# A change to a kernel

A Trainium2 kernel in raw Bass. Each change is traced through the code before it is run; then its result is given, and at the end why.

## The inputs

From the reference program:

~~~python
kernel_name = 'mk_conv_seq_d2_conv_nchw512_r2_19dfc5'
~~~

The reference program's inputs, by name, type and shape:

~~~text
x: float32 [16, 256, 32, 32]
L0_conv_gn_w: float32 [256]
L0_conv_gn_b: float32 [256]
L0_conv_qkv_w: float32 [768, 256]
L0_conv_qkv_b: float32 [768]
L0_conv_proj_w: float32 [256, 256]
L0_conv_proj_b: float32 [256]
L1_conv_router_w: float32 [8, 256]
L1_conv_router_b: float32 [8]
L1_conv_w1: float32 [8, 64, 256, 1, 1]
L1_conv_w2: float32 [8, 64, 64, 3, 3]
L1_conv_w3: float32 [8, 256, 64, 1, 1]
L1_conv_g1: float32 [64]
L1_conv_b1: float32 [64]
L1_conv_m1: float32 [64]
L1_conv_v1: float32 [64]
L1_conv_g2: float32 [64]
L1_conv_b2: float32 [64]
L1_conv_m2: float32 [64]
L1_conv_v2: float32 [64]
L1_conv_g3: float32 [256]
L1_conv_b3: float32 [256]
L1_conv_m3: float32 [256]
L1_conv_v3: float32 [256]
~~~

## The kernel

This version passes the check below. Parts that the changes do not touch are left out, as marked.

~~~python
from contextlib import ExitStack
import numpy as np
import concourse.bass as bass
from concourse import mybir
F32 = mybir.dt.float32
F32R = mybir.dt.float32r
ALU = mybir.AluOpType
ACT = mybir.ActivationFunctionType
AX = mybir.AxisListType
B, C, H, W = 16, 256, 32, 32
N = H * W
P = 128
CC = C // P
HEADS, D = 4, 64
PAIRS = HEADS // 2
HALF = 512
NH = N // HALF
KT = N // P
QT = HALF // P
BLOCKS = PAIRS * NH
STEPS = BLOCKS * KT
GROUP = 8
SUBSETS = 2 * NH
# ... lines 24 to 26 left out
PW = W + 2
PAD = (H + 2) * PW
TAPS = 6
# ... lines 30 to 55 stand in the diff
        def sb(name, shape, dt=F32):
            return ctx.enter_context(nc.sbuf_tensor(name, shape, dt))
        def pb(name, shape):
            return ctx.enter_context(nc.psum_tensor(name, shape, F32))
        def sem(name):
            return ctx.enter_context(nc.semaphore(name))
# ... lines 62 to 68 left out
        negeye = sb("negeye", [P, P])
# ... lines 70 to 81 left out
        Q1 = sb("Q1", [P, HEADS, N], F32R)
        Q2 = sb("Q2", [P, HEADS, N], F32R)
        K1 = sb("K1", [P, HEADS, N], F32R)
        K2 = sb("K2", [P, HEADS, N], F32R)
        V = sb("V", [P, PAIRS, KT, P])
        v_next = sb("v_next", [P, KT, P])
        prob = sb("prob", [P, PBUF, 2, HALF])
# ... lines 89 to 95 stand in the diff
        hpad = sb("hpad", [P, PAD + 2])
        h2 = sb("h2", [P, HALF])
# ... lines 98 to 105 stand in the diff
        gdev = sb("gdev", [P, CC, SUBSETS])
        gdev2 = sb("gdev2", [P, CC, SUBSETS])
        gvar_in = sb("gvar_in", [P, CC])
# ... lines 109 to 121 left out
        S = pb("S", [P, 2, 2, HALF])
        MS = pb("MS", [P, 2, HALF])
        PV = pb("PV", [P, HALF])
        SB = pb("SB", [P, HALF])
# ... lines 126 to 130 left out
        w_hi_ready = sem("w_hi_ready")
        bn_pow = sem("bn_pow")
        xin_loaded = sem("xin_loaded")
# ... lines 134 to 140 stand in the diff
        pv_done = sem("pv_done")
        add_done = sem("add_done")
        o_saved = sem("o_saved")
        o_norm = sem("o_norm")
# ... lines 145 to 151 stand in the diff
        per_image = {"bias": 1, "row": BLOCKS, "qk": 8, "v": 4, "z": 4, "proj": 4, "gna": 1, "gnb": 1, "router": 1, "conv1": 1, "conv2": 1, "conv3": 4}
        qk_hi = sem("qk_hi")
        qk_lo = sem("qk_lo")
# ... lines 155 to 173 left out
        PAIR_BANKS = [MS[:, :, :], S[:, 0, :, :], S[:, 1, :, :]]
        def in_turn(jobs, all_banks=len(EPILOGUE)):
            turns = []
            for kind, _, f in jobs:
                if kind == "conv2":
                    turns.append((kind, f, turns[-1][2], None))
                else:
                    n = sum(t[0] != "conv2" for t in turns)
                    bank = BANKS[n % (len(BANKS) if n < all_banks else 2)]
                    users = [t for t in turns if t[2] is bank and t[0] != "conv2a"]
# ... lines 184 to 186 left out
        def wait(eng, s, value):
            if not isinstance(value, int) or value > 0:
                eng.wait_ge(s, value)
        def adds_reading(g_image, s):
# ... lines 191 to 213 stand in the diff
            return slice(64 - 64 * a, 128 - 64 * a)
        def px(hf):
            return slice(hf * HALF, hf * HALF + HALF)
        @block.sync
        def _(sp):
            def load_xin(i):
                if not isinstance(i, int) or i > 0:
                    wait(sp, xsplit_ready, 2 * i)
                sp.dma_start(xin[:, :, :], x[i]).then_inc(xin_loaded, 16)
            def load_x2(i):
# ... lines 224 to 230 stand in the diff
                for a in range(2):
                    sp.wait_ge(qk_hi, 2 * (8 * i + f) + a + 1)
                    h = 2 * p + a
                    if kind:
# ... lines 235 to 241 stand in the diff
                for a in range(2):
                    r = 64 - 64 * a
                    sp.dma_start(Q2[r:r + 1, 2 * p + a, px(hf)].bitcast(F32),
                                 mrow[QT * a:QT * a + QT, :].bitcast(F32)).then_inc(rows_loaded, 16)
            def shift_h(i):
                sp.wait_ge(read["conv1"], i + 1)
                sp.dma_start(hpad[64:128, 0:PAD], hpad[0:64, 1:PAD + 1]).then_inc(h_saved, 16)
            def store(i, f):
                oc, hf = f // NH, f % NH
                sp.wait_ge(y_ready, 4 * i + f + 1)
# ... lines 252 to 259 stand in the diff
                            rows(i + di, f)
                        if kind == "conv1":
# ... lines 262 to 271 stand in the diff
            sp.dma_start(w_stage, wqkv).then_inc(wqkv_loaded, 16)
            sp.dma_start(negeye[:, :], neg_eye).then_inc(rest_loaded, 16)
            sp.dma_start(wp[:, :, :], wproj).then_inc(rest_loaded, 16)
            sp.dma_start(wr[:, :, :], wrouter).then_inc(rest_loaded, 16)
            sp.dma_start(rbias[:, :], router_b).then_inc(rest_loaded, 16)
            sp.dma_start(ex[:, :, :], experts).then_inc(rest_loaded, 16)
            for f in range(5):
                dup(0, f)
            sp.wait_ge(consts_set, CONSTS_SET)
# ... lines 281 to 285 left out
            for f in range(4):
                sp.wait_ge(y_stored[f], 16 * B)
        @block.gpsimd
        def _(pool):
# ... lines 290 to 297 left out
            count = 1
            fills = [(ones[:, :], 1.0), (hpad[:, :], 0.0), (mix3[:, :, :], 0.0)]
# ... lines 300 to 303 left out
            for dst, value in fills:
                nc.gpsimd.memset(dst, value).then_inc(consts_set, 1)
                count += 1
                pool.wait_ge(consts_set, count)
            def section(i, first, last):
                for s in range(STEPS):
                    b, j = s // KT, s % KT
                    acc = psum_p[:, b % 2, :, :]
                    if j == 1:
                        wait(pool, filled["z"], BLOCKS * i + b - 1)
                    if j > 0:
                        pool.wait_ge(exp_done, STEPS * i + s + 1)
                        if j > 1:
# ... lines 317 to 323 stand in the diff
        def _(pe):
            def split_mm(dst, wl, xl, pairs):
                k = 0
                for c in range(CC):
                    for w, m in pairs:
                        last = nc.tensor.matmul(dst, wl(w, c), xl(m, c), start=(k == 0), stop=(k == 3 * CC - 1))
                        k += 1
                return last
            def job(kind, i, f, before, bank=SB[:, :], at_end=False):
                for k, bi, bf in before:
                    pe.wait_ge(read[k], done(k, bi, bf))
# ... lines 335 to 354 left out
                elif kind == "z":
                    pe.wait_ge(add_done, adds_reading(i, KT * f + KT - 1))
                    for a in range(2):
                        last = nc.tensor.matmul(bank[own(a), :], ones[:, 0:D], psum_p[:, f % 2, a, :], start=True, stop=True)
                elif kind == "proj":
                    hf, oc = f // CC, f % CC
                    if oc == 0:
                        pe.wait_ge(o_norm, BLOCKS * i + BLOCKS - 1 + hf)
                    for c in range(CC):
# ... lines 364 to 371 stand in the diff
                        for c in range(CC):
                            last = nc.tensor.matmul(bank[:, oc:oc + 1], wp[:, c, oc * P:oc * P + P], vec[:, V_QKVB + 4 + c:V_QKVB + 5 + c],
                                                    start=(c == 0), stop=(c == CC - 1))
                elif kind == "router":
# ... lines 376 to 378 left out
                elif kind == "conv1":
# ... lines 380 to 384 left out
                elif kind in ("conv2a", "conv2"):
# ... lines 386 to 390 left out
                    for tap in (range(3) if kind == "conv2a" else range(3, 6)):
                        dy, dx = tap % 3, 2 * (tap // 3)
                        for hf in range(NH):
                            at = (dy + hf * rows_hf) * PW + dx
                            src = hpad[:, at:at + rows_hf * PW].rearrange("p (r w) -> p r w", w=PW)[:, :, 0:W]
                            last = nc.tensor.matmul(bank[own(hf), :], mix[:, M1 + tap * WID:M1 + tap * WID + WID], src,
                                                    start=(tap == 0), stop=(tap == TAPS - 1))
                elif kind == "conv3":
                    oc, hf = f // NH, f % NH
                    if f == 0:
                        pe.wait_ge(read["conv2"], i + 1)
                        if at_end:
                            pe.wait_ge(mix_rest_ready, 2)
                    last = nc.tensor.matmul(bank, mix3[:, hf, oc * P:oc * P + P], h2[:, :], start=True, stop=True)
# ... lines 405 to 426 stand in the diff
                wait(pe, exp_done, STEPS * i + s - 1)
                for a in range(2):
                    h = 2 * p + a
                    nc.tensor.matmul(S[:, s % 2, a, :], K1[:, h, kt * P:kt * P + P], Q1[:, h, px(hf)], start=True, stop=False)
                    if kt == 0 and a == 0:
                        pe.wait_ge(rows_loaded, 32 * (BLOCKS * i + b + 1))
                    last = nc.tensor.matmul(S[:, s % 2, a, :], K2[:, h, kt * P:kt * P + P], Q2[:, h, px(hf)], start=False, stop=True)
                last.then_inc(s_done, 1)
            def pv(i, s):
                b, kt = s // KT, s % KT
                if s == 0:
                    pe.wait_ge(read["v"], 4 * i + 4)
                if s == KT * NH:
                    pe.wait_ge(v1_loaded, 16 * i + 16)
                if kt == 0:
                    wait(pe, o_saved, BLOCKS * i + b)
                pe.wait_ge(exp_done, STEPS * i + s + 1)
                for a in range(2):
                    last = nc.tensor.matmul(PV[own(a), :], V[:, b // NH, kt, a * D:a * D + D], prob[:, s % PBUF, a, :],
                                            start=(kt == 0), stop=(kt == KT - 1))
                last.then_inc(pv_done, 1)
            pe.wait_ge(norm_loaded, 32)
            turns = in_turn(PROLOGUE, len(BANKS))
# ... lines 450 to 494 stand in the diff
        @block.scalar
        def _(act):
            def exps(i, s):
                before = s - PBUF if s >= PBUF else max(r for r in range(STEPS) if r % PBUF == s % PBUF) - STEPS
                wait(act, pv_done, STEPS * i + before + 1)
                if before >= 0:
                    act.wait_ge(add_done, adds_reading(i, before))
                elif not isinstance(i, int) or i > 0:
                    act.wait_ge(add_done, adds_reading(i - 1, STEPS + before))
                act.wait_ge(s_done, STEPS * i + s + 1)
# ... lines 505 to 512 stand in the diff
                    act.wait_ge(filled["qk"], 8 * i + f + 1)
                    wait(act, qk_lo, 8 * i + f - 1)
                    dst = Q1 if isq else K1
                    col = V_QKVB + (0 if isq else 2) + p
                    nc.scalar.activation(qk_raw[:, f % 2, :], bank, ACT.Identity, bias=vec[:, col:col + 1]).then_inc(read["qk"], 1)
                    act.wait_ge(read["qk"], 8 * i + f + 1)
                    wait(act, s_done, STEPS * (i - 1) + KT * NH * (p + 1))
                    for a in range(2):
                        nc.scalar.activation(dst[own(a), 2 * p + a, px(hf)], qk_raw[own(a), f % 2, :], ACT.Copy).then_inc(qk_hi, 1)
                elif kind == "v":
                    act.wait_ge(filled["v"], 4 * i + f + 1)
                    wait(act, pv_done, STEPS * (i - 1) + KT * NH)
                    wait(act, v1_loaded, 16 * i)
                    src = bank.rearrange("p (t q n) -> p t q n", t=2, q=PAIRS)
                    nc.scalar.activation(V[:, 0, 2 * f:2 * f + 2, :], src[:, :, 0, :], ACT.Copy)
                    nc.scalar.activation(v_next[:, 2 * f:2 * f + 2, :], src[:, :, 1, :], ACT.Copy).then_inc(read["v"], 1)
                elif kind == "z":
                    act.wait_ge(filled["z"], 4 * i + f + 1)
                    wait(act, o_norm, 4 * i + f - 1)
                    nc.scalar.activation(rz[:, f % 2, :], bank, ACT.Copy).then_inc(read["z"], 1)
                elif kind == "router":
                    act.wait_ge(read["router"], i + 1)
                    nc.scalar.activation(rexp[:, :], logit[:, :], ACT.Exp, scale=-1.0).then_inc(rexp_ready, 1)
                elif kind == "conv1":
                    act.wait_ge(filled["conv1"], i + 1)
                    rows_hf = H // NH
                    for hf in range(NH):
                        at = (1 + hf * rows_hf) * PW + 1
                        dst = hpad[0:64, at:at + rows_hf * PW].rearrange("p (r w) -> p r w", w=PW)[:, :, 0:W]
                        src = bank[own(hf), :].rearrange("p (r w) -> p r w", w=W)
                        last = nc.scalar.activation(dst, src, ACT.Relu, bias=bn_c[own(hf), 0:1], scale=bn_s[own(hf), 0:1])
                    last.then_inc(read["conv1"], 1)
                elif kind == "conv2":
                    act.wait_ge(filled["conv2"], i + 1)
                    nc.scalar.activation(h2[:, :], bank, ACT.Relu, bias=bn_c[:, 1:2], scale=bn_s[:, 1:2]).then_inc(read["conv2"], 1)
                elif kind == "conv3":
                    oc = f // NH
                    act.wait_ge(read["conv3"], 4 * i + f + 1)
                    nc.scalar.activation(y[:, f % YBUF, :], y[:, f % YBUF, :], ACT.Relu, bias=bn_c[:, 2 + oc:3 + oc]).then_inc(y_ready, 1)
            def normalise(i, c):
                if c == 0:
                    act.wait_ge(aff, 3 * i + 3)
                    wait(act, filled["qk"], 8 * i)
                nc.scalar.activation(x_hi[:, c, :], xin[:, c, :], ACT.Identity, bias=gbi[:, c:c + 1], scale=gsc[:, c:c + 1])
                nc.scalar.activation(xin[:, c, :], xin[:, c, :], ACT.Identity, bias=gbi[:, c:c + 1],
                                     scale=gsc[:, c:c + 1]).then_inc(xn_ready, 1)
            act.wait_ge(wqkv_loaded, 16)
            nc.scalar.activation(w_hi[:, :, :], w_stage, ACT.Copy).then_inc(w_hi_ready, 1)
            for c in range(CC):
                normalise(0, c)
            for kind, f, bank, _ in in_turn(PROLOGUE, len(BANKS)):
                job(kind, 0, f, bank)
# ... lines 565 to 587 stand in the diff
        def _(dve):
            def stats(i, c):
                dve.wait_ge(xin_loaded, 16 * i + 16)
                for hf in range(NH):
                    last = nc.vector.bn_stats(bst[:, c, 2 * hf:2 * hf + 2, :].rearrange("p s k -> p (s k)"), xin[:, c, px(hf)])
                last.then_inc(stats_ready, 1)
            def affine(i):
                dve.wait_ge(rs_ready, i + 1)
                nc.vector.tensor_tensor(gsc[:, :], grs[:, :], vec[:, V_GNW:V_GNW + CC], ALU.mult).then_inc(aff, 1)
                dve.wait_ge(aff, 3 * i + 1)
                nc.vector.tensor_tensor(gms[:, :], gsum[:, :, 1], gsc[:, :], ALU.mult).then_inc(aff, 1)
                dve.wait_ge(aff, 3 * i + 2)
                nc.vector.tensor_tensor(gbi[:, :], vec[:, V_GNB:V_GNB + CC], gms[:, :], ALU.subtract).then_inc(aff, 1)
            def split_x(i, c):
                dve.wait_ge(xn_ready, 2 * i + c + 1)
                wait(dve, filled["qk"], 8 * i)
# ... lines 604 to 616 stand in the diff
            def job(kind, i, f, bank=SB[:, :]):
                if kind in ("gna", "gnb", "proj", "router", "conv3", "row", "bias"):
                    dve.wait_ge(filled[kind], done(kind, i, f))
                if kind == "gna":
                    nc.vector.reduce_sum(gsum[:, :, :], bank[:, 0:CC * SUBSETS * 3].rearrange("p (c s k) -> p c k s", c=CC, k=3),
                                         AX.X).then_inc(read["gna"], 1)
                    dve.wait_ge(read["gna"], i + 1)
# ... lines 624 to 631 left out
                elif kind == "bias":
                    nc.vector.tensor_tensor(pbias[:, :], bank[:, 0:CC], vec[:, V_PROJB:V_PROJB + CC], ALU.add).then_inc(read["bias"], 1)
                elif kind == "gnb":
                    nc.vector.reduce_sum(gvar_of[:, :], bank[:, 0:CC * SUBSETS].rearrange("p (c s) -> p c s", c=CC),
                                         AX.X).then_inc(read["gnb"], 1)
                    dve.wait_ge(read["gnb"], i + 1)
                    dve.wait_ge(gvar_part, i + 1)
                    nc.vector.tensor_tensor(gvar[:, :], gvar_of[:, :], gvar_in[:, :], ALU.add).then_inc(gvar_ready, 1)
                elif kind == "qk":
                    p, isq, hf = f // 4, f % 4 // 2, f % 2
                    hi = Q1 if isq else K1
                    for a in range(2):
                        h = 2 * p + a
                        dve.wait_ge(qk_hi, 2 * (8 * i + f) + a + 1)
                        dst = Q2[own(a), h, px(hf)] if isq else K1[other(a), h, px(hf)]
                        last = nc.vector.tensor_tensor(dst, qk_raw[own(a), f % 2, :], hi[own(a), h, px(hf)].bitcast(F32), ALU.subtract)
                    last.then_inc(qk_lo, 1)
                elif kind == "proj":
                    hf, oc = f // CC, f % CC
                    dve.wait_ge(x2_loaded, 16 * i + 16)
                    nc.vector.scalar_tensor_tensor(out=x2[:, oc, px(hf)], in0=bank, scalar=pbias[:, oc:oc + 1],
                                                   in1=x2[:, oc, px(hf)], op0=ALU.add, op1=ALU.add,
                                                   accum_out=pool4[:, oc, hf:hf + 1]).then_inc(read["proj"], 1)
                    if f == 3:
                        dve.wait_ge(read["proj"], 4 * i + 4)
# ... lines 657 to 661 left out
                elif kind == "router":
                    nc.vector.scalar_tensor_tensor(out=logit[:, :], in0=bank[:, 0:E], scalar=1.0 / N, in1=rbias[:, :],
                                                   op0=ALU.mult, op1=ALU.add).then_inc(read["router"], 1)
                elif kind == "conv3":
                    oc, hf = f // NH, f % NH
                    if f >= YBUF:
                        wait(dve, y_stored[f - YBUF], 16 * i + 16)
                    else:
                        wait(dve, y_stored[f + YBUF if f + YBUF < 4 else f], 16 * i)
                    nc.vector.scalar_tensor_tensor(out=y[:, f % YBUF, :], in0=bank, scalar=bn_s[:, 2 + oc:3 + oc],
                                                   in1=x2[:, oc, px(hf)], op0=ALU.mult, op1=ALU.add).then_inc(read["conv3"], 1)
            def reciprocal(i, f, part):
                cols = slice(part * HALF // 2, (part + 1) * HALF // 2)
# ... lines 675 to 685 stand in the diff
                nc.vector.tensor_scalar(rden[:, :], rexp[:, :], 1.0, None, ALU.add).then_inc(rw_chain, 1)
                dve.wait_ge(rw_chain, 2 * i + 1)
                nc.vector.reciprocal(rw[:, :], rden[:, :]).then_inc(rw_chain, 1)
                dve.wait_ge(rw_chain, 2 * i + 2)
            def mix_experts(i, e0, e1):
                for e in range(e0, e1):
                    if e == 0:
                        gates(i)
                        wait(dve, filled["conv3"], 4 * i)
                        nc.vector.tensor_scalar(mix[:, :], ex[:, 0, :], rw[:, 0:1], None, ALU.mult).then_inc(mix_chain, 1)
                    else:
                        dve.wait_ge(mix_chain, E * i + e)
                        nc.vector.scalar_tensor_tensor(out=mix[:, :], in0=ex[:, e, :], scalar=rw[:, e:e + 1], in1=mix[:, :],
                                                       op0=ALU.mult, op1=ALU.add).then_inc(mix_chain, 1)
                    if e == E - 1:
                        dve.wait_ge(mix_chain, E * i + E)
                        for hf in range(NH):
                            last = nc.vector.tensor_copy(mix3[own(hf), hf, :], mix[own(hf), M1 + M2:MIX])
                        last.then_inc(mix_ready, 1)
            def mix_last(i):
                gates(i)
                n = E * i
                for c0, c1 in ((0, M1), (M1, M1 + M2), (M1 + M2, MIX)):
                    for e in range(E):
                        if e == 0:
                            if c0 == 0:
                                dve.wait_ge(filled["conv3"], 4 * i)
# ... lines 713 to 733 left out
            for kind, f, bank, _ in turns[:BEFORE_PAIRS]:
                job(kind, 0, f, bank)
                if kind == "gnb":
# ... lines 737 to 739 left out
                    split_x(0, 0)
                    split_x(0, 1)
            dve.wait_ge(bn_pow, 1)
            nc.vector.tensor_tensor(bn_s[:, :], bn_rs[:, :], vec[:, V_G:V_G + 4], ALU.mult).then_inc(dve_set, 1)
            dve.wait_ge(dve_set, 3)
            nc.vector.tensor_tensor(bn_ms[:, :], bn_s[:, :], vec[:, V_M:V_M + 4], ALU.mult).then_inc(dve_set, 1)
# ... lines 746 to 757 stand in the diff
                if n == 8:
                    job("row", 0, 0)
            dve.wait_ge(consts_set, CONSTS_SET)
# ... lines 761 to 801 stand in the diff
_ORDER = ["x", "vecs", "router_b", "wqkv", "wproj", "wrouter", "experts", "neg_eye", "group_avg"]
def _chunks(v):
# ... lines 804 to 844 left out
~~~

## The check

Each version is built for the chip and then run in the instruction-level simulator with its race detector on. The run must end, and the outputs must be finite and agree with the reference within bounds. A version can fail by a data race, a semaphore race, a deadlock, NaN or inf, wrong values, a read of memory that it has not written, or a refusal by the build. The simulator fills memory that was never written with NaN and refuses most reads of bytes that still belong to an earlier tile. The race detector takes semaphore waits and drains, with what follows from them, as order. Queue order serves between TensorE's matmuls and transposes, except in the row-tile case below; on another engine it does not order a compute instruction's write after an earlier compute instruction's read, whatever the distance. It also counts as data races, when nothing orders them, two engines on one PSUM bank and 32-partition quadrant, reads included; two matmuls from different row tiles of one tiling mode into one bank and quadrant; and two Pool instructions in which different Q7 cores both read or both write the same 16 partitions, the cores being counted from each operand's start partition. A wait on an engine's compute instruction covers its earlier compute instructions. Most reads of SBUF or PSUM bytes last written under another tensor's name are refused, padding included.

## Change 1, to the kernel above

~~~diff
--- before.py
+++ after.py
@@ -30,26 +30,30 @@
 M1, M2, M3 = CC * WID, TAPS * WID, C
 MIX = M1 + M2 + M3
 YBUF = 3
-PBUF = 3
+PBUF = 4
 V_GNW, V_GNB, V_QKVB, V_PROJB, V_G, V_B, V_M, V_V = 0, 2, 4, 10, 12, 16, 20, 24
 VECS = 28
-SIDE = {
-    0: [("z", -1, 3)], 1: [("qk", 0, 5), ("proj", -1, 0)], 2: [("qk", 0, 6), ("qk", 0, 7)], 3: [("proj", -1, 1)],
-    4: [None, ("row", 0, 1)], 5: [("proj", -1, 2)], 7: [("proj", -1, 3), ("gna", 1, 0)],
-    8: [("router", -1, 0), ("gnb", 1, 0)], 12: [None, ("row", 0, 2)], 15: [None, ("z", 0, 0)], 16: [("qk", 1, 0)],
-    17: [("qk", 1, 1)], 18: [("qk", 1, 2)], 19: [("qk", 1, 3)], 20: [("conv1", -1, 0)], 21: [("row", 0, 3)],
-    22: [("v", 1, 0), ("v", 1, 1)], 23: [("conv2a", -1, 0)], 24: [("conv2", -1, 0), ("z", 0, 1)],
-    25: [None, ("conv3", -1, 0)], 26: [None, ("z", 0, 2)], 27: [None, ("conv3", -1, 1)], 28: [None, ("v", 1, 2)],
-    29: [("conv3", -1, 2), ("row", 1, 0)], 30: [("v", 1, 3), ("conv3", -1, 3)], 31: [("qk", 1, 4)],
-}
-NORMALISE = {0: (-1, 3), 21: (0, 0), 26: (0, 1), 29: (0, 2)}
+TURNS = STEPS // 2
+MID = {0: [("qk", 0, 5)], 1: [("qk", 0, 7)], 2: [("row", 0, 1)], 3: [("proj", -1, 2)], 4: [("gnb", 1, 0)],
+       5: [("router", -1, 0)], 6: [("row", 0, 2)], 8: [("qk", 1, 0)], 9: [("qk", 1, 2)], 10: [("row", 0, 3)],
+       11: [("v", 1, 1)], 12: [("v", 1, 2)], 13: [("conv3", -1, 0)], 14: [("row", 1, 0), ("conv3", -1, 2)],
+       15: [("qk", 1, 4)]}
+LATE = {0: [("qk", 0, 6)], 1: [("proj", -1, 0)], 2: [("proj", -1, 1)], 3: [("gna", 1, 0)], 4: [("proj", -1, 3)],
+        8: [("qk", 1, 1)], 9: [("qk", 1, 3)], 10: [("v", 1, 0)], 13: [("conv3", -1, 1)], 14: [("conv3", -1, 3)],
+        15: [("v", 1, 3)]}
+HALVES = {0: [("z", -1, 3)], 4: [("z", 0, 0)], 8: [("z", 0, 1)], 11: [("conv1", -1, 0)],
+          12: [("conv2a", -1, 0), ("conv2", -1, 0)], 13: [("z", 0, 2)]}
 PROLOGUE = [("gna", 0, 0), ("gnb", 0, 0)] + [("qk", 0, f) for f in range(4)] + [("v", 0, f) for f in range(4)] + [("qk", 0, 4), ("bias", 0, 0)]
 EPILOGUE = ([("z", 0, 3)] + [("proj", 0, f) for f in range(4)] + [("router", 0, 0), ("conv1", 0, 0),
             ("conv2a", 0, 0), ("conv2", 0, 0)] + [("conv3", 0, f) for f in range(4)])
-FILLS_AHEAD = 6
-FILLS = [3, 3, 2, 2, 0, 3, 3, 2, 3, 1, 2, 3, 1, 1, 1, 1, 2, 2, 3, 2, 2, 0, 3, 2, 3, 3, 1, 3, 1, 2, 3, 1]
-STATS_STEPS, AFFINE_STEP, NORM_STEPS, SPLIT_STEPS = (3, 6), 9, (11, 14), (13, 14)
-MIX_STEPS = {8: 1, 10: 1, 12: 2, 14: 1, 16: 1, 17: 1, 18: 1}
+AHEAD = 4
+FIRST_PAIRS = 8 + AHEAD
+RECIPROCAL_1 = {1: (-1, 3), 5: (0, 0), 10: (0, 1), 14: (0, 2)}
+RECIPROCAL_2 = {2: (-1, 3), 6: (0, 0), 11: (0, 1), 15: (0, 2)}
+NORMALISE = {2: (-1, 3), 6: (0, 0), 11: (0, 1), 15: (0, 2)}
+STATS_0, STATS_1, AFFINE, NORM, SPLIT, RSTD_STEP = 2, 3, 5, 6, 7, 10
+MIX_MID = {6: 1, 11: 1}
+MIX_LATE = {6: 1, 7: 1, 8: 1, 9: 1, 10: 2}
 def build(nc, x, vecs, router_b, wqkv, wproj, wrouter, experts, neg_eye, group_avg, out):
     ctx = ExitStack()
     with ctx:
@@ -89,7 +93,6 @@
         w_stage = prob[:, :, :, :].rearrange("p b a n -> p (b a n)")[:, 0:CC * 3 * C].rearrange("p (c n) -> p c n", c=CC)
         psum_p = sb("psum_p", [P, 2, 2, HALF])
         qk_raw = sb("qk_raw", [P, 2, HALF])
-        o_raw = sb("o_raw", [P, 2, HALF])
         rz = sb("rz", [P, 2, HALF])
         o = sb("o", [P, CC, N])
         x2 = sb("x2", [P, CC, N])
@@ -98,8 +101,7 @@
         y = sb("y", [P, YBUF, HALF])
         mix = sb("mix", [P, MIX])
         mix3 = sb("mix3", [P, NH, C])
-        mx = sb("mx", [P, 2, 2 * QT, NH])
-        mx1 = sb("mx1", [P, 2 * QT])
+        mx = sb("mx", [P, 2, 2 * QT])
         mrow = sb("mrow", [2 * QT, P], F32R)
         bst = sb("bst", [P, CC, SUBSETS, 3])
         gsum = sb("gsum", [P, CC, 3])
@@ -134,7 +136,7 @@
         x2_loaded = sem("x2_loaded")
         v1_loaded = sem("v1_loaded")
         rows_loaded = sem("rows_loaded")
-        dup_loaded = [sem(f"dup{n}_loaded") for n in range(PAIRS)]
+        dup_loaded = [sem(f"dup{f}_loaded") for f in range(8)]
         y_stored = [sem(f"y{f}_stored") for f in range(4)]
         s_done = sem("s_done")
         exp_done = sem("exp_done")
@@ -145,7 +147,6 @@
         rz_ready = sem("rz_ready")
         max_filled = sem("max_filled")
         max_read = sem("max_read")
-        max_ready = sem("max_ready")
         h_saved = sem("h_saved")
         filled = {k: sem(k + "_filled") for k in ("qk", "v", "z", "proj", "gna", "gnb", "router", "conv1", "conv2", "conv3", "row", "bias")}
         read = {k: sem(k + "_read") for k in ("qk", "v", "z", "proj", "gna", "gnb", "router", "conv1", "conv2", "conv3", "row", "bias")}
@@ -191,23 +192,21 @@
             return g_image * (STEPS - BLOCKS) + (s // KT) * (KT - 1) + max(1, s % KT)
         def done(kind, i, f):
             return per_image[kind] * i + f + 1
-        def jobs_of(s, first, last):
-            gone = {-1} if first else set()
-            gone |= {1} if last else set()
-            return [j for j in SIDE.get(s, []) if j and j[1] not in gone]
+        def jobs_of(place, t, first, last):
+            return [j for j in place.get(t, []) if not (first and j[1] < 0) and not (last and j[1] > 0)]
+        def all_jobs(t, first, last):
+            return jobs_of(MID, t, first, last) + jobs_of(LATE, t, first, last) + jobs_of(HALVES, t, first, last)
+        def in_range(di, first, last):
+            return not (first and di < 0) and not (last and di > 0)
         def sections(eng, section):
             section(0, True, False)
             section(1, False, False)
             with eng.Fori(2, B - 1) as i:
                 section(i, False, False)
             section(B - 1, False, True)
-        def is_second(s, job):
-            return SIDE[s].index(job) == 1
-        def fills_at(i, s, last):
-            first_fill = 16 + FILLS_AHEAD + sum(FILLS[:s])
-            fills = [divmod(n, 16) for n in range(first_fill, first_fill + FILLS[s])]
-            return [(i + b // BLOCKS, b % BLOCKS, m) for b, m in fills if not (last and b >= BLOCKS)]
-        FIRST_PAIRS = (16 + FILLS_AHEAD) // 2
+        def fill_at(i, n, last):
+            b, m = divmod(n + 8 + AHEAD, 8)
+            return None if last and b >= BLOCKS else (i + b // BLOCKS, b % BLOCKS, m)
         def own(a):
             return slice(64 * a, 64 * a + 64)
         def other(a):
@@ -224,7 +223,8 @@
                 wait(sp, read["conv3"], 4 * i)
                 sp.dma_start(x2[:, :, :], x[i]).then_inc(x2_loaded, 16)
             def load_v1(i):
-                sp.wait_ge(pv_done, STEPS * i + 1)
+                wait(sp, pv_done, STEPS * i)
+                sp.wait_ge(read["v"], 4 * i + 4)
                 sp.dma_start(V[:, 1, :, :], v_next[:, :, :]).then_inc(v1_loaded, 16)
             def dup(i, f):
                 p, kind, hf = f // 4, f % 4 // 2, f % 2
@@ -235,7 +235,7 @@
                         src, dst = Q1[own(a), h, px(hf)], Q1[other(a), h, px(hf)]
                     else:
                         src, dst = K1[own(a), h, px(hf)], K2[own(a), h, px(hf)]
-                    sp.dma_start(dst.bitcast(F32), src.bitcast(F32)).then_inc(dup_loaded[p], 16)
+                    sp.dma_start(dst.bitcast(F32), src.bitcast(F32)).then_inc(dup_loaded[f], 16)
             def rows(i, b):
                 p, hf = b // NH, b % NH
                 sp.wait_ge(read["row"], BLOCKS * i + b + 1)
@@ -252,8 +252,10 @@
                 sp.dma_start(out[i, :, oc, px(hf)], y[:, f % YBUF, :]).then_inc(y_stored[f], 16)
             def section(i, first, last):
                 load_v1(i)
-                for s in range(STEPS):
-                    for kind, di, f in jobs_of(s, first, last):
+                if not last:
+                    load_xin(i + 1)
+                for t in range(TURNS):
+                    for kind, di, f in all_jobs(t, first, last):
                         if kind == "qk":
                             dup(i + di, f)
                         if kind == "row":
@@ -262,10 +264,7 @@
                             shift_h(i + di)
                         if kind == "conv3":
                             store(i + di, f)
-                    if s == STEPS - 1:
-                        load_x2(i)
-                    if s == 0 and not last:
-                        load_xin(i + 1)
+                load_x2(i)
             load_xin(0)
             sp.dma_start(vec[:, :], vecs).then_inc(norm_loaded, 16)
             sp.dma_start(gavg[:, :], group_avg).then_inc(norm_loaded, 16)
@@ -317,7 +316,7 @@
                             pool.wait_ge(add_done, adds_reading(i, s) - 1)
                         first_in = prob[:, (s - 1) % PBUF, :, :] if j == 1 else acc
                         nc.gpsimd.tensor_tensor(acc, first_in, prob[:, s % PBUF, :, :], ALU.add).then_inc(add_done, 1)
-                    if s == AFFINE_STEP - 1 and not last:
+                    if s == RSTD_STEP and not last:
                         rstd(i + 1)
             sections(pool, section)
         @block.tensor
@@ -364,8 +363,8 @@
                         last = nc.tensor.matmul(bank, wp[:, c, oc * P:oc * P + P], o[:, c, px(hf)],
                                                 start=(c == 0), stop=(c == CC - 1))
                 elif kind == "row":
-                    pe.wait_ge(max_ready, BLOCKS * i + f + 1)
-                    last = nc.tensor.matmul(bank[0:2 * QT, 0:P], mx1[:, :], negeye[:, :], start=True, stop=True)
+                    pe.wait_ge(max_read, 8 * (BLOCKS * i + f + 1))
+                    last = nc.tensor.matmul(bank[0:2 * QT, 0:P], mx[:, f % 2, :], negeye[:, :], start=True, stop=True)
                 elif kind == "bias":
                     pe.wait_ge(rest_loaded, 16 * 5)
                     for oc in range(CC):
@@ -405,22 +404,25 @@
                 if kind != "conv2a":
                     last.then_inc(filled[kind], 1)
             def max_fill(i, b, m):
-                p, hf, a, t, nh = b // NH, b % NH, m // (2 * QT), m // 2 % QT, m % 2
-                h = 2 * p + a
+                p, hf = b // NH, b % NH
+                h = 2 * p + m // QT
                 if m == 0:
-                    pe.wait_ge(qk_lo, 8 * i + 4 * p + 4)
-                    pe.wait_ge(dup_loaded[p], 32 * 4 * (i + 1))
-                wait(pe, max_read, 64 * i + 16 * b + m - 1)
-                q0 = hf * HALF + t * P
-                nc.tensor.matmul(MS[:, m % 2, :], Q1[:, h, q0:q0 + P], K1[:, h, px(nh)],
-                                 start=True, stop=True).then_inc(max_filled, 1)
-            def max_fill_pair(n, b, m):
+                    pe.wait_ge(qk_lo, 8 * i + 4 * p + 3 + hf)
+                    for f in range(4 * p, 4 * p + 3) if hf == 0 else (4 * p + 3,):
+                        pe.wait_ge(dup_loaded[f], 32 * i + 32)
+                pe.wait_ge(max_read, 32 * i + 8 * b + m)
+                q0 = hf * HALF + m % QT * P
+                for nh in range(NH):
+                    last = nc.tensor.matmul(MS[:, nh, :], Q1[:, h, q0:q0 + P], K1[:, h, px(nh)], start=True, stop=True)
+                last.then_inc(max_filled, 1)
+            def max_fill_pair(n):
                 if n >= 3:
-                    pe.wait_ge(max_read, 2 * (n - 2))
-                h, q0 = m // (2 * QT), b * HALF + m // 2 % QT * P
+                    pe.wait_ge(max_read, n - 2)
+                h, q0 = n % 8 // QT, n // 8 * HALF + n % QT * P
                 for nh in range(NH):
-                    nc.tensor.matmul(PAIR_BANKS[n % 3][:, nh, :], Q1[:, h, q0:q0 + P], K1[:, h, px(nh)],
-                                     start=True, stop=True).then_inc(max_filled, 1)
+                    last = nc.tensor.matmul(PAIR_BANKS[n % 3][:, nh, :], Q1[:, h, q0:q0 + P], K1[:, h, px(nh)],
+                                            start=True, stop=True)
+                last.then_inc(max_filled, 1)
             def scores(i, s):
                 b, kt = s // KT, s % KT
                 p, hf = b // NH, b % NH
@@ -450,45 +452,41 @@
             for kind, f, bank, last_user in turns[:BEFORE_PAIRS]:
                 job(kind, 0, f, [(last_user[0], 0, last_user[1])] if last_user else [], bank)
             pe.wait_ge(qk_lo, 4)
-            pe.wait_ge(dup_loaded[0], 32 * 4)
+            for f in range(4):
+                pe.wait_ge(dup_loaded[f], 32)
             for n in range(FIRST_PAIRS):
-                max_fill_pair(n, n // 8, 2 * n % 16)
+                max_fill_pair(n)
                 if n in JOB_AFTER_PAIR:
                     kind, f, bank, last_user = turns[BEFORE_PAIRS + JOB_AFTER_PAIR.index(n)]
                     job(kind, 0, f, [(last_user[0], 0, last_user[1])], bank)
                 if n == 9:
                     pe.wait_ge(read["qk"], 5)
                     job("row", 0, 0, [])
-            pe.wait_ge(max_read, 2 * FIRST_PAIRS)
+            pe.wait_ge(max_read, FIRST_PAIRS)
             pe.wait_ge(consts_set, CONSTS_SET)
             scores(0, 0)
-            last_job = SIDE[max(SIDE)][-1]
+            scores(0, 1)
             def section(i, first, last):
-                held = [("row", 0, 0)] if first else [(last_job[0], i - 1 + last_job[1], last_job[2])]
-                for s in range(STEPS):
-                    fills = fills_at(i, s, last)
-                    jobs = jobs_of(s, first, last)
-                    if s < STEPS - 1:
-                        scores(i, s + 1)
-                    elif not last:
-                        scores(i + 1, 0)
-                    for at in fills[0:1]:
-                        max_fill(*at)
-                    for second in (False, True):
-                        for j in jobs:
-                            if is_second(s, j) == second:
-                                kind, di, f = j
-                                job(kind, i + di, f, [] if kind == "conv2" else held)
-                                held = [(kind, i + di, f)]
-                        if not second:
-                            for at in fills[1:2]:
-                                max_fill(*at)
-                            pv(i, s)
-                            for at in fills[2:]:
-                                max_fill(*at)
+                held = [("row", 0, 0)] if first else [("v", i, 3)]
+                for t in range(TURNS):
+                    for half, place in ((0, MID), (1, LATE)):
+                        if t < TURNS - 1:
+                            scores(i, 2 * t + 2 + half)
+                        elif not last:
+                            scores(i + 1, half)
+                        at = fill_at(i, 2 * t + half, last)
+                        if at:
+                            max_fill(*at)
+                        for kind, di, f in jobs_of(place, t, first, last):
+                            job(kind, i + di, f, held)
+                            held = [(kind, i + di, f)]
+                    pv(i, 2 * t)
+                    pv(i, 2 * t + 1)
+                    for kind, di, f in jobs_of(HALVES, t, first, last):
+                        job(kind, i + di, f, [] if kind == "conv2" else held)
+                        held = [(kind, i + di, f)]
             sections(pe, section)
-            kind, di, f = [j for s in sorted(SIDE) for j in jobs_of(s, False, True)][-1]
-            pe.wait_ge(read[kind], done(kind, B - 1 + di, f))
+            pe.wait_ge(read["z"], BLOCKS * B - 1)
             pe.wait_ge(o_saved, BLOCKS * B)
             for kind, f, bank, last_user in in_turn(EPILOGUE):
                 job(kind, B - 1, f, [(last_user[0], B - 1, last_user[1])] if last_user else [], bank, at_end=True)
@@ -505,8 +503,8 @@
                 nc.scalar.activation(prob[:, s % PBUF, :, :], S[:, s % 2, :, :], ACT.Exp, scale=D ** -0.5).then_inc(exp_done, 1)
             def save_o(i, b):
                 act.wait_ge(pv_done, STEPS * i + KT * b + KT)
-                wait(act, o_norm, BLOCKS * i + b - 1)
-                nc.scalar.activation(o_raw[:, b % 2, :], PV[:, :], ACT.Copy).then_inc(o_saved, 1)
+                wait(act, filled["proj"], 4 * (i - 1) + 2 + 2 * (b % NH))
+                nc.scalar.activation(o[:, b // NH, px(b % NH)], PV[:, :], ACT.Copy).then_inc(o_saved, 1)
             def job(kind, i, f, bank=SB[:, :]):
                 if kind == "qk":
                     p, isq, hf = f // 4, f % 4 // 2, f % 2
@@ -565,23 +563,23 @@
             act.wait_ge(dve_set, DVE_SET)
             act.wait_ge(consts_set, CONSTS_SET)
             exps(0, 0)
+            exps(0, 1)
             def section(i, first, last):
-                for s in range(STEPS):
-                    if s % KT == 0:
-                        if s:
-                            save_o(i, s // KT - 1)
-                        elif not first:
-                            save_o(i - 1, BLOCKS - 1)
-                    if s < STEPS - 1:
-                        exps(i, s + 1)
-                    elif not last:
-                        exps(i + 1, 0)
-                    for kind, di, f in jobs_of(s, first, last):
+                for t in range(TURNS):
+                    for half, place in ((0, MID), (1, LATE)):
+                        if t < TURNS - 1:
+                            exps(i, 2 * t + 2 + half)
+                        elif not last:
+                            exps(i + 1, half)
+                        for kind, di, f in jobs_of(place, t, first, last):
+                            job(kind, i + di, f)
+                        if t == NORM and not last:
+                            normalise(i + 1, half)
+                    if t % 4 == 3:
+                        save_o(i, t // 4)
+                    for kind, di, f in jobs_of(HALVES, t, first, last):
                         job(kind, i + di, f)
-                    if s in NORM_STEPS and not last:
-                        normalise(i + 1, NORM_STEPS.index(s))
             sections(act, section)
-            save_o(B - 1, BLOCKS - 1)
             for kind, f, bank, _ in in_turn(EPILOGUE):
                 job(kind, B - 1, f, bank)
         @block.vector
@@ -604,13 +602,11 @@
                 nc.vector.tensor_tensor(x_lo[:, c, :], xin[:, c, :], x_hi[:, c, :].bitcast(F32),
                                         ALU.subtract).then_inc(xsplit_ready, 1)
             def max_reduce(i, b, m):
-                n = 64 * i + 16 * b + m + 1
+                n = 32 * i + 8 * b + m + 1
+                if m == 0:
+                    wait(dve, filled["row"], BLOCKS * i + b - 1)
                 dve.wait_ge(max_filled, n)
-                nc.vector.reduce_max(mx[:, b % 2, m // 2, m % 2:m % 2 + 1], MS[:, m % 2, :], AX.X).then_inc(max_read, 1)
-                if m == 15:
-                    dve.wait_ge(max_read, n)
-                    wait(dve, filled["row"], BLOCKS * i + b)
-                    nc.vector.tensor_tensor(mx1[:, :], mx[:, b % 2, :, 0], mx[:, b % 2, :, 1], ALU.max).then_inc(max_ready, 1)
+                nc.vector.reduce_max(mx[:, b % 2, m:m + 1], MS[:, :, :], AX.XY).then_inc(max_read, 1)
             def row(i, b):
                 wait(dve, rows_loaded, 32 * (BLOCKS * i + b))
                 nc.vector.tensor_copy(mrow[:, :], SB[0:2 * QT, 0:P]).then_inc(read["row"], 1)
@@ -675,11 +671,9 @@
                 dve.wait_ge(read["z"], 4 * i + f + 1)
                 nc.vector.reciprocal(rz[:, f % 2, cols], rz[:, f % 2, cols]).then_inc(rz_ready, 1)
             def normalise_o(i, f):
-                reciprocal(i, f, 1)
                 dve.wait_ge(rz_ready, 2 * (4 * i + f) + 2)
                 dve.wait_ge(o_saved, BLOCKS * i + f + 1)
-                wait(dve, filled["proj"], 4 * i)
-                nc.vector.tensor_tensor(o[:, f // NH, px(f % NH)], o_raw[:, f % 2, :], rz[:, f % 2, :],
+                nc.vector.tensor_tensor(o[:, f // NH, px(f % NH)], o[:, f // NH, px(f % NH)], rz[:, f % 2, :],
                                         ALU.mult).then_inc(o_norm, 1)
             def gates(i):
                 dve.wait_ge(rexp_ready, i + 1)
@@ -746,12 +740,8 @@
             dve.wait_ge(dve_set, 4)
             nc.vector.tensor_tensor(bn_c[:, :], vec[:, V_B:V_B + 4], bn_ms[:, :], ALU.subtract).then_inc(dve_set, 1)
             for n in range(FIRST_PAIRS):
-                b, m = n // 8, 2 * n % 16
-                dve.wait_ge(max_filled, 2 * n + 2)
-                nc.vector.reduce_max(mx[:, b, m // 2, :], PAIR_BANKS[n % 3], AX.X).then_inc(max_read, 2)
-                if n == 7:
-                    dve.wait_ge(max_read, 16)
-                    nc.vector.tensor_tensor(mx1[:, :], mx[:, 0, :, 0], mx[:, 0, :, 1], ALU.max).then_inc(max_ready, 1)
+                dve.wait_ge(max_filled, n + 1)
+                nc.vector.reduce_max(mx[:, n // 8, n % 8:n % 8 + 1], PAIR_BANKS[n % 3], AX.XY).then_inc(max_read, 1)
                 if n - 1 in JOB_AFTER_PAIR:
                     kind, f, bank, _ = turns[BEFORE_PAIRS + JOB_AFTER_PAIR.index(n - 1)]
                     job(kind, 0, f, bank)
@@ -761,41 +751,39 @@
             dve.wait_ge(rest_loaded, 16 * 5)
             def section(i, first, last):
                 mixed = 0
-                for s in range(STEPS):
-                    fills = fills_at(i, s, last)
-                    jobs = jobs_of(s, first, last)
-                    slow = [j for j in jobs if j[0] == "qk" or is_second(s, j)]
-                    for at in fills[0:1]:
-                        max_reduce(*at)
-                    for kind, di, f in jobs:
-                        if (kind, di, f) not in slow:
+                for t in range(TURNS):
+                    for half, place in ((0, MID), (1, LATE)):
+                        at = fill_at(i, 2 * t + half, last)
+                        if at:
+                            max_reduce(*at)
+                        for kind, di, f in jobs_of(place, t, first, last):
                             job(kind, i + di, f)
-                    for at in fills[1:2]:
-                        max_reduce(*at)
-                    for kind, di, f in slow:
-                        job(kind, i + di, f)
-                    for at in fills[2:]:
-                        max_reduce(*at)
-                    if s in NORMALISE and not (first and NORMALISE[s][0] < 0):
-                        di, f = NORMALISE[s]
-                        reciprocal(i + di, f, 0)
-                    if s - 1 in NORMALISE and not (first and NORMALISE[s - 1][0] < 0):
-                        di, f = NORMALISE[s - 1]
-                        normalise_o(i + di, f)
-                    if s in STATS_STEPS and not last:
-                        stats(i + 1, STATS_STEPS.index(s))
-                    if s == AFFINE_STEP and not last:
-                        affine(i + 1)
-                    if s in SPLIT_STEPS and not last:
-                        split_x(i + 1, SPLIT_STEPS.index(s))
-                    if s in MIX_STEPS and not first:
-                        mix_experts(i - 1, mixed, mixed + MIX_STEPS[s])
-                        mixed += MIX_STEPS[s]
+                        if half == 0:
+                            if t in RECIPROCAL_1 and in_range(RECIPROCAL_1[t][0], first, last):
+                                reciprocal(i + RECIPROCAL_1[t][0], RECIPROCAL_1[t][1], 0)
+                            if t in RECIPROCAL_2 and in_range(RECIPROCAL_2[t][0], first, last):
+                                reciprocal(i + RECIPROCAL_2[t][0], RECIPROCAL_2[t][1], 1)
+                        elif t in NORMALISE and in_range(NORMALISE[t][0], first, last):
+                            normalise_o(i + NORMALISE[t][0], NORMALISE[t][1])
+                        if not last:
+                            if half == 1 and t == STATS_0:
+                                stats(i + 1, 0)
+                            if half == 0 and t == STATS_1:
+                                stats(i + 1, 1)
+                            if half == 1 and t == AFFINE:
+                                affine(i + 1)
+                            if t == SPLIT:
+                                split_x(i + 1, half)
+                        count = (MIX_LATE if half else MIX_MID).get(t, 0)
+                        if count and not first:
+                            mix_experts(i - 1, mixed, mixed + count)
+                            mixed += count
             sections(dve, section)
             for kind, f, bank, _ in in_turn(EPILOGUE):
                 job(kind, B - 1, f, bank)
                 if kind == "z":
                     reciprocal(B - 1, f, 0)
+                    reciprocal(B - 1, f, 1)
                     normalise_o(B - 1, f)
                 if kind == "router":
                     mix_last(B - 1)
~~~

### Trace

1. Hunks in order.
 - Constants: `PBUF` 3 to 4. `SIDE` becomes `MID`/`LATE`/`HALVES` over 16 turns of two steps, with new tables for reciprocals, normalise and mix.
 - Buffers: `o_raw` and `mx1` go, `mx` becomes [P, 2, 8].
 - Semaphores: eight `dup_loaded`; `max_ready` goes.
 - SP: `load_v1` waits changed, `load_xin` first, `load_x2` last.
 - Pool: `RSTD_STEP`.
 - PE: "row" reads `mx`, fills are whole pairs in `MS`, scores run two ahead, new final wait.
 - ACT: `save_o` writes `o`, two exps ahead.
 - DVE: `AX.XY` maxima, `normalise_o` in place, new schedule.

2. Space. `prob` grows by 2*512*4 = 4096 bytes, `o_raw` frees 4096, and `mx`/`mx1` shrink. The total does not grow. `w_stage` takes 1536 floats of `prob`; `exps(0, 1)` follows `act.wait_ge(dve_set, DVE_SET)` just as `exps(0, 0)` does.

3. Is a `prob` slot overwritten early? With 32 % 4 == 0, `before` is s-4 throughout. At s=4, ACT waits pv_done 1 and adds_reading(0,0)=1, which is the add that reads slots 0 and 1. At s=0 of image 1 it waits pv_done 29 and adds_reading(0,28)=21+4=25. PE turn t issues pv(2t), pv(2t+1), while ACT turn t needs pv(2t-2) and pv(2t-1), both from turn t-1. Safe and without a cycle.

4. Scores into `S[:, s % 2]`: the wait is exp_done STEPS*i+s-1, so exps(s-2). At turn 0, scores(2) needs exps(0), issued by ACT before its section. `scores(0, 1)` follows max_read 12, which frees the S banks used as `PAIR_BANKS`.

5. Fills. Prologue n=0..11 covers block 0 and block 1 m 0..3; `max_fill_pair` n=3 waits max_read 1, which frees bank 0. In the section, n=0 gives divmod(12,8)=(1,4); n=4 is (2,0) at turn 2; n=20 is the next image's (0,0) at turn 10; n=31 is (1,3). The next section starts again at (1,4). `max_fill` waits max_read 32i+8b+m, all earlier reductions, before it writes both MS banks; `max_reduce` waits max_filled one higher. PE and DVE therefore alternate on those banks. In the last section n>=20 returns None on both engines.

6. Do fills read Q1/K1 before they are written? Block 2 at turn 2 waits qk_lo 8i+7 and dups 4, 5, 6; qk 5 and 6 are in turn 0 and 7 in turn 1. Block 3 at turn 6 waits qk_lo 8i+8 and dup 7. The next image's block 0 at turn 10 waits dups 0..2, whose qk jobs are in turns 8 and 9. Each dup semaphore carries two 16s per image and the wait takes the full 32, as the Trainium skill's DMA page demands. The next image's dup is held behind ACT's s_done wait, so the value cannot run ahead of a pending PE wait.

7. `mx` reuse: `max_reduce` m=0 of block b waits filled row 4i+b-1, which is row b-2, the last reader of `mx[b % 2]`. Row 1 at turn 2 needs max_read 16; block 1 finishes in turn 1. Row (1,0) at turn 14 needs the fills of turns 10..13. Column m = head*4+tile, and `rows` takes `mrow[QT * a:...]`, so the layout agrees. The XY reduction of [P,2,512] gives one element, matching `m:m+1`.

8. Rows arrive in time: block 1 scores start at turn 3, row at turn 2; block 2 at turn 7, row at 6; block 3 at 11, row at 10; next block 0 at turn 15, row at 14. SP's earlier waits in each case belong to earlier turns.

9. `o` in place: is it overwritten before proj reads it? `save_o(i, b)` waits filled proj 4(i-1)+2+2*(b%2). Proj f reads half f//2, so half 0 is released after two and half 1 after four. Proj 0 and 1 are in turns 1 and 2, and save_o 0 in turn 3; proj 2 and 3 in turns 3 and 4, and save_o 1 in turn 7. `normalise_o` waits o_saved and both rz_ready halves. Proj half 0 waits o_norm 4i+3, covering blocks 0 and 2. Every access is ordered.

10. `z`: f=-1,3 in turn 0, reciprocals in turns 1 and 2, normalise turn 2; 0 in 4/5/6; 1 in 8/10/11; 2 in 13/14/15. ACT's wait o_norm 4i+f-1 for `rz[f % 2]` is always met by an earlier normalise. Pool's j=1 wait for block 2 (s=17) needs z 0 from turn 4. `PV`: pv(8) in turn 4 waits o_saved 4i+1, saved at ACT turn 3.

11. V: `load_v1` waits pv_done 32i and read v 4i+4, so both its target and `v_next` are safe. `v` jobs start at turn 10, past pv 15. `load_x2(i)` waits read conv3 4i, whose last job is in turn 14, and SP's store precedes it.

12. Group norm chain: stats in turns 2 and 3 (before LATE gna in turn 3), gnb turn 4, Pool rstd after step 10, affine turn 5, normalise turn 6, split turn 7, qk turn 8. Pool step 10 needs only exps(10), from ACT turn 4, so affine cannot close a loop. Mix counts sum to 8, as the old table did, ending at turn 11 MID before conv1 in the same turn's HALVES.

13. SB hand-over: each job waits for `held`; the section ends with v(1,3), matching `("v", i, 3)`. conv2 directly follows conv2a.

14. Does the final wait cover the last SB reader? In the last section the last job is conv3(B-2,3) at turn 14, yet PE waits read z 4B-1, from turn 13. DVE might still be reading SB as the epilogue writes. However, ACT's conv3 job waits read conv3 4i+f+1 in turn 14, before `save_o` in turn 15, and PE waits `o_saved` BLOCKS*B. That orders the read before the write. The `BANKS` list is left out, but MS, S and PV are also released by row 3, exp_done and o_saved.

15. Nothing found fails. The riskiest new access is the epilogue's write of SB after conv3, closed by `pe.wait_ge(o_saved, BLOCKS * B)` through ACT's wait; next is `o` reused in place, closed by the filled proj wait. The residual doubt is a left-out wait whose count depends on the old schedule. The expected result is a clean run.

Verdict before the run: it passes the check (chance of passing: 85 in 100).

### Result

The version passed the check. It also gave the right result on a Trainium2 chip.

## Why change 1 passed

A near version failed with a semaphore race:

~~~text
SemaphoreRace: SP (I-98) increments semaphore 112:dup1_loaded from 96 to 112 and is not ordered after PE (I-1156)'s wait for it >= 96, which can be met by SP (I-78) (incremented it to 16), SP (I-80) (incremented it to 32), SP (I-90) (incremented it to 48), SP (I-92) (incremented it to 64), SP (I-94) (incremented it to 80), SP (I-96) (incremented it to 96) and also by SP (I-80) (incremented it to 32), SP (I-90) (incremented it to 48), SP (I-92) (incremented it to 64), SP (I-94) (incremented it to 80), SP (I-96) (incremented it to 96) and this update: on hardware the wait may pass after either.
~~~

From that version to this one:

~~~diff
--- before.py
+++ after.py
@@ -137,5 +137,5 @@
         v1_loaded = sem("v1_loaded")
         rows_loaded = sem("rows_loaded")
-        dup_loaded = [sem(f"dup{n}_loaded") for n in range(PAIRS)]
+        dup_loaded = [sem(f"dup{f}_loaded") for f in range(8)]
         y_stored = [sem(f"y{f}_stored") for f in range(4)]
         s_done = sem("s_done")
@@ -236,5 +236,5 @@
                     else:
                         src, dst = K1[own(a), h, px(hf)], K2[own(a), h, px(hf)]
-                    sp.dma_start(dst.bitcast(F32), src.bitcast(F32)).then_inc(dup_loaded[p], 16)
+                    sp.dma_start(dst.bitcast(F32), src.bitcast(F32)).then_inc(dup_loaded[f], 16)
             def rows(i, b):
                 p, hf = b // NH, b % NH
@@ -409,5 +409,6 @@
                 if m == 0:
                     pe.wait_ge(qk_lo, 8 * i + 4 * p + 3 + hf)
-                    pe.wait_ge(dup_loaded[p], 32 * (4 * i + 3 + hf))
+                    for f in range(4 * p, 4 * p + 3) if hf == 0 else (4 * p + 3,):
+                        pe.wait_ge(dup_loaded[f], 32 * i + 32)
                 pe.wait_ge(max_read, 32 * i + 8 * b + m)
                 q0 = hf * HALF + m % QT * P
@@ -452,5 +453,6 @@
                 job(kind, 0, f, [(last_user[0], 0, last_user[1])] if last_user else [], bank)
             pe.wait_ge(qk_lo, 4)
-            pe.wait_ge(dup_loaded[0], 32 * 4)
+            for f in range(4):
+                pe.wait_ge(dup_loaded[f], 32)
             for n in range(FIRST_PAIRS):
                 max_fill_pair(n)
~~~

The easiest place to break was the wait for the duplicated operands. For `hf == 0`, block 2's first maximum fill waits for dups 4, 5 and 6 but not 7.

The near version counted all four on `dup_loaded[p]` and waited `32 * (4 * i + 3 + hf)`, which is 96 for image 0. The message shows SP's I-78 to I-96 raising `dup1_loaded` to 96, and I-98 going on to 112 with nothing ordering it after PE's I-1156 or after all of the increments that the wait counted. Those are likely dups 4, 5, 6 and then the first copy of 7. The wait could therefore be met without one of the earlier copies.

Here `.then_inc(dup_loaded[f], 16)` gives each f its own counter. Two copies make 32, and `pe.wait_ge(dup_loaded[f], 32 * i + 32)` takes all of them. The next image's copies cannot add early: they wait for `qk_hi`, and ACT first waits `s_done, STEPS * (i - 1) + KT * NH * (p + 1)`, which PE reaches only after that fill wait.

The original kernel shared the counter but waited for the full `32 * 4 * (i + 1)`.

The rule is the message's. The Trainium skill's DMA page agrees: copies in flight on one semaphore can fill each other's count. The near version on a chip: not run.

The trace in hindsight. The forecast was right. Step 6 decided it: separate counters, the full 32, and the next image's dup behind `s_done`. It closed the real risk briefly, while step 15 ranked other accesses higher.

Step 12 is false in "Pool step 10 needs only exps(10)". It also waits `add_done` at `adds_reading(i, s) - 1`, 28i+8, and step 9 ahead of it on Pool waits `filled["z"]` at 4i. Both come from earlier work (z 3 of the previous image is in turn 0), so no loop arises.

The recounted numbers 29 and 25 in step 3, (1, 4) in step 5 and 4B-1 in step 14 hold.

Step 14's bank list and step 12's `rstd` body rested partly on left-out lines; the pass, on the chip too, settles those doubts for this version.

To carry over. When a wait is narrowed to some of the DMAs that count on one semaphore, check whether a later DMA can add to that count while ordered neither after the wait nor after the increments that the wait counts. A separate counter, waited for in full and held back until its next use, closes it.
